# A change to a kernel

A Trainium2 kernel in raw Bass. Each change is traced through the code before it is run; then its result is given, and at the end why.

## The inputs

The reference program's inputs, by name, type and shape:

~~~text
L0_attn_x: float32 [1, 1024, 512]
L0_attn_wq_a: float32 [128, 512]
L0_attn_q_a_ln_w: float32 [128]
L0_attn_wq_b: float32 [4096, 128]
L0_attn_wkv_a: float32 [96, 512]
L0_attn_kv_a_ln_w: float32 [32]
L0_attn_wkv_b: float32 [6144, 32]
L0_attn_wo: float32 [512, 4096]
L0_ffn_gate_w: int32 [1376, 512]
L0_ffn_gate_s: float32 [1]
L0_ffn_up_w: int32 [1376, 512]
L0_ffn_up_s: float32 [1]
L0_ffn_down_w: int32 [512, 1376]
L0_ffn_down_s: float32 [1]
L0_c: float32 [1, 512]
L0_wmod: float32 [512, 3072]
~~~

## The kernel

This version passes the check below. Parts that the changes do not touch are left out, as marked.

~~~python
import concourse.bass as bass
from concourse import mybir
from concourse.alu_op_type import AluOpType as ALU
from contextlib import ExitStack
import math
import numpy as np
F32 = mybir.dt.float32
F32R = mybir.dt.float32r
BF16 = mybir.dt.bfloat16
I32 = mybir.dt.int32
ACT = mybir.ActivationFunctionType
AX = mybir.AxisListType
P = 128
S, D, H = 1024, 512, 32
R, L, HALF = 128, 32, 32
NOPE, VD = 64, 128
I = 1376
G, HG = 8, 4
KR = 2 * HALF + L
KD = D // P
NS = S // P
QB = 512
NQB = S // QB
# ... lines 24 to 28 left out
STEPS = [(qb, kt) for qb in range(NQB) for kt in range((qb + 1) * QB // P)]
# ... lines 30 to 32 left out
ROWS = R + KR + 2 * HALF
KV = R + 2 * HALF
MOD_ORDER = [1, 0, 4, 3, 2, 5]
def maxima_parts():
    parts = []
    for qt in range(NS):
        for lo in range(0, (qt + 1) * P, 512):
            w = min(512, (qt + 1) * P - lo)
            n = 512 // w
# ... lines 42 to 48 stand in the diff
    return (NOPE + 2 * HALF) ** -0.5 * m * m
def width(s):
    qb, kt = STEPS[s]
    return min(QB, (qb + 1) * QB - kt * P)
# ... lines 53 to 57 left out
NEXP = len(EXPS)
FIRST_EXP = [min(e for e in range(NEXP) if EXPS[e][0] == s) for s in range(NSTEP)]
LAST_EXP = [max(e for e in range(NEXP) if EXPS[e][0] == s) for s in range(NSTEP)]
# ... lines 61 to 67 stand in the diff
VALUES = [due(n, VALUE_LAG) for n in range(NUNIT)]
SUMS = [due(n, ADD_LAG) for n in range(NUNIT)]
LATE_VALUES = [s for n in range(NUNIT) for ago, s in VALUES[n] if ago]
LATE_SUMS = [s for n in range(NUNIT) for ago, s in SUMS[n] if ago]
def blocks_of(qb):
    return (qb + 1) * QB // P
class Signals:
    def __init__(self, sem):
        self.c, self.small, self.rope, self.tables, self.wa = (
            sem("c_loaded"), sem("small_loaded"), sem("rope_loaded"), sem("tables_loaded"), sem("wa_loaded"))
        self.x = [sem(f"x_tile{st}") for st in range(NS)]
        self.wm = [sem(f"wmod{n}_loaded") for n in range(6)]
        self.w, self.xr, self.wv = sem("weights_loaded"), sem("x_reloaded"), sem("wv_loaded")
        self.wo = [sem("wo_even_loaded"), sem("wo_odd_loaded")]
        self.const, self.one, self.silu, self.scb = sem("constants"), sem("bias_row"), sem("silu_c"), sem("scb")
        self.lnq, self.bias = sem("lnq_scaled"), sem("projection_bias")
        self.m, self.mc = sem("mod_products"), sem("mod_copied")
        self.mv, self.sq, self.rs, self.xn = sem("moments"), sem("roots"), sem("rstd"), sem("x_normal")
        self.wah, self.wal = sem("wa_high"), sem("wa_low")
        self.tr, self.hi, self.lo = sem("h_turned"), sem("h_high"), sem("h_low")
        self.pj, self.ss, self.rt, self.inv = sem("projected"), sem("squares"), sem("rms_roots"), sem("rms_inverse")
        self.cr, self.kr, self.t2 = sem("latents_read"), sem("key_made"), sem("latents_turned")
        self.qh, self.ql = sem("latents_high"), sem("latents_low")
        self.wf, self.wh, self.wl = sem("w_folded"), sem("w_high"), sem("w_low")
        self.side, self.free = sem("side_filled"), [sem(f"side_bank{b}_free") for b in range(3)]
        self.rp = sem("rotary_products")
        self.re, self.th, self.lh, self.tl = sem("rotated"), sem("rot_high"), sem("latent_high"), sem("rot_low")
        self.q = [[sem(f"q_half{hf}_sent{h}") for h in range(HG)] for hf in range(2)]
        self.nm, self.nd = sem("maxima_joined"), sem("maxima_sent")
# ... lines 97 to 110 left out
        self.st = [sem("stored_even"), sem("stored_odd")]
class Memory:
    def __init__(self, nc):
        self.nc = nc
        self.at = 16512
        take = self.take
        self.ident = take("ident", [P, P])
# ... lines 118 to 120 left out
        self.lnq = take("lnq", [P, 1])
        self.cT = take("cT", [P, KD])
        self.silu_c = take("silu_c", [P, KD])
        self.ffn_s = take("ffn_s", [P, 3])
        self.mod_col = take("mod_col", [P, 4, KD])
        self.eps = take("eps", [P, 2])
        moments = self.at
        self.NMa = take("NMa", [P, 2, HG, NS // 2])
# ... lines 129 to 134 stand in the diff
        self.Q = take("Q", [P, 2, 2, NQB, HG, QB], F32R)
        self.TQ = take("TQ", [P, 3, 2, S], F32R)
        wide = self.at
# ... lines 138 to 147 left out
        big = self.at
# ... lines 149 to 159 left out
        self.NM = take("NM", [HG * NS, P], F32R)
        self.identb = take("identb", [P, P], BF16)
        self.maskb = take("maskb", [P, P], BF16)
        self.at = wide
        self.WA = take("WA", [P, KD, ROWS])
        self.WAH = take("WAH", [P, KD, ROWS], F32R)
# ... lines 166 to 172 stand in the diff
        self.ms = take("ms", [P, 2, 2])
        self.rms = take("rms", [P, 2, 2])
# ... lines 175 to 185 stand in the diff
        self.DI = take("DI", [P, 2, D], I32)
        self.at = big
        self.AH = take("AH", [P, 2, G, P], F32R)
# ... lines 189 to 192 left out
        self.at = big
        self.DH = take("DH", [P, NCH, D], F32R)
        self.DL = take("DL", [P, NCH, D], F32R)
        self.at = rest
# ... lines 197 to 209 left out
        self.wmod = [self.PR[:, 0], self.PR[:, 1], late_mod[2], late_mod[0], late_mod[0], late_mod[1]]
# ... lines 211 to 217 left out
    def take(self, name, shape, dt=F32):
        size = 2 if dt == BF16 else 4
        for n in shape[1:]:
            size *= n
        offset = self.at
        self.at += (size + 31) // 32 * 32
        assert self.at <= 229344, name
        return self.nc.alloc_sbuf_tensor_at(name, shape, dt, offset=offset)
    def hidden_part(self, hl, b):
        whole = self.Q[:, b, hl].rearrange("p f h q -> p (f h q)")
        lo = whole.shape[1] // 2 if b == 0 else 0
# ... lines 229 to 231 left out
    def slot(self, s):
        qb, kt = STEPS[s]
# ... lines 234 to 236 left out
QUERY_PLACES = [(0.10, ("w", 0), 0.5), (0.105, ("w", 1), 0.15), (0.11, ("w", 2), 0.15), (0.26, ("even", 0), 1.2),
                (0.29, ("odd", 0), 1.2), (0.34, ("lat", 0), 0.7), (0.38, ("split", 0), 0.0),
                (0.47, ("even", 1), 1.2), (0.50, ("odd", 1), 1.2), (0.55, ("lat", 1), 0.7), (0.60, ("split", 1), 0.0)]
WINDOW_US = 57.0
SLACK = 0.04
# ... lines 242 to 271 stand in the diff
        places += [(0.15, ("den", w - 1, 1), 0.7), (0.16, ("inv", w - 1, 1), 0.8), (0.24, ("norm", w - 1, 1), 0.0)]
    places += [(0.42, ("den", w, 0), 0.7), (0.43, ("inv", w, 0), 0.8), (0.50, ("norm", w, 0), 0.0)]
    places.sort(key=lambda x: x[0])
    table = []
    free = 0.0
    for n in range(NUNIT):
        place = (n + 1) / NUNIT
# ... lines 279 to 286 stand in the diff
            names.append(name)
            free = max(free, place) + busy / WINDOW_US
        table.append(names)
    return table
# ... lines 291 to 297 stand in the diff
    for w in range(G):
        for names in TABLES[w]:
# ... lines 300 to 302 left out
TURN = side_turns()
DEN0 = {w: TURN[("den", w, 0)] for w in range(G)}
DEN1 = {w: TURN[("den", w, 1)] for w in range(G)}
def bank_of(turn):
    return 5 + turn % 3
def freed(key):
    return TURN[key] // 3 + 1
def sp_program(nc, t, out, M, S_):
    sp = nc.sync
    def wait_free(engine, key):
        engine.wait_ge(S_.free[TURN[key] % 3], freed(key))
    def load_mod(n):
        sp.dma_start(M.wmod[n], t["wmod"][MOD_ORDER[n]]).then_inc(S_.wm[n], 16)
    def load_weights(g):
        if g > 0:
            sp.wait_ge(S_.wl, g)
        sp.dma_start(M.WP[:], t["wq_pe"][g]).then_inc(S_.w, 16)
        sp.dma_start(M.WN[:].rearrange("p h r -> p (h r)"), t["wq_nope"][g]).then_inc(S_.w, 16)
        sp.dma_start(M.WK[:].rearrange("p h r -> p (h r)"), t["wk"][g]).then_inc(S_.w, 16)
    def send_queries(g, hf):
        cols = slice(hf * QB, hf * QB + QB)
        sp.wait_ge(S_.tl, 2 * g + hf + 1)
        if g > 1:
            sp.wait_ge(S_.sc, NEXP * (g - 2) + (FIRST_EXP[4] if hf == 0 else NEXP))
        for h in range(HG):
# ... lines 328 to 340 stand in the diff
        sp.dma_start(M.WO[m % 2], t["wo"][m].rearrange("p (h d) -> p h d", h=HG)).then_inc(S_.wo[m % 2], 16)
    def load_chunk(ch):
        b, m = ch % 2, P if ch < NC else IT
        for k, name in ((0, "gate_w"), (1, "up_w")):
            sp.dma_start(M.WI[:, b, k, :, 0:m], t[name][:, :, ch * P:ch * P + m]).then_inc(S_.fw[b], 16)
# ... lines 346 to 360 stand in the diff
    load_weights(1)
# ... lines 362 to 376 stand in the diff
            send_queries(w + 2, 0)
        if w == G - 2:
            for hf in range(2):
                for h in range(HG):
                    sp.wait_ge(S_.q[hf][h], 16 * G)
            sp.dma_start(M.x1, t["x"].rearrange("(n p) d -> p n d", p=P)).then_inc(S_.xr, 16)
            sp.dma_start(M.RE[:].rearrange("p a b -> p (a b)"), t["wv"]).then_inc(S_.wv, 16)
# ... lines 384 to 391 left out
    for ch in range(2, NCH):
        sp.wait_ge(S_.fl, ch - 1)
        sp.wait_ge(S_.fdl, ch - 1)
        load_chunk(ch)
# ... lines 396 to 402 stand in the diff
    pe = nc.tensor
    def mod_columns(n, dst):
        pe.wait_ge(S_.wm[n], 16)
        for d in range(KD):
            for k in range(KD):
                ins = pe.matmul(dst[:, d:d + 1], M.wmod[n][:, k, d * P:(d + 1) * P], M.silu_c[:, k:k + 1],
                                start=(k == 0), stop=(k == KD - 1))
        return ins
    def mod_rows(n, dst):
        pe.wait_ge(S_.wm[4 + n], 16)
        pe.wait_ge(S_.scb, 1)
        for k in range(KD):
            ins = pe.matmul(dst, M.scb[:, k, :], M.wmod[4 + n][:, k, :], start=(k == 0), stop=(k == KD - 1))
# ... lines 416 to 422 stand in the diff
    def turn_inputs(st):
        b = st % 2
        pe.wait_ge(S_.xn, st + 1)
# ... lines 426 to 432 stand in the diff
        pe.wait_ge(S_.hi, st + 1)
# ... lines 434 to 446 stand in the diff
        ins.then_inc(S_.pj, 1)
    def turn_latents(st):
        b = st % 2
        half = PS[:, 4, :]
        pe.wait_ge(S_.kr, st + 1)
        if st >= 1:
            pe.wait_ge(S_.ql, st)
        pe.transpose(half[:, 0:P], M.qn[:, b, :], M.ident[:])
        pe.transpose(half[0:KR, P:2 * P], M.key[:, b, :], M.ident[:]).then_inc(S_.t2, 1)
    def side_bank(turn):
        if turn >= 3:
            pe.wait_ge(S_.free[turn % 3], turn // 3)
        return PS[:, bank_of(turn), :]
    def fold_nope(g, i):
        bank = side_bank(TURN[("w", g, i)])
# ... lines 462 to 465 left out
    def project_queries(kind, g, hf):
        block = ("even", "odd", "lat").index(kind)
        cols = slice(hf * 512, hf * 512 + 512)
        bank = side_bank(TURN[(kind, g, hf)])
        pe.wait_ge(S_.wl, g + 1)
        if g == 0:
            pe.wait_ge(S_.ql, NS // 2 * (hf + 1))
# ... lines 473 to 475 left out
    def maxima_part(g, k):
        qt, lo, w, h0, n = PARTS[k]
        bank = side_bank(TURN[("part", g, k)])
        diagonal = (qt + 1) * P == lo + w
        qs = slice(qt % 4 * P, qt % 4 * P + P)
        for i in range(n):
            pe.wait_ge(S_.q[qt // 4][h0 + i], 16 * (g + 1))
            ins = pe.matmul(bank[:, i * w:(i + 1) * w], M.Q[0:KR, g % 2, 0, qt // 4, h0 + i, qs],
                            M.KH[0:KR, lo:lo + w], start=(i == 0), stop=(i == n - 1 and not diagonal))
        if diagonal:
# ... lines 486 to 500 stand in the diff
        for h in range(HG):
            ins = pe.matmul(bank[h * L:(h + 1) * L, :], M.ones[:], M.SUM[qb][:, h, :], start=True, stop=True)
        ins.then_inc(S_.side, 1)
    def fold_values(m):
        bank = side_bank(TURN[("fold", G - 1, m)])
# ... lines 506 to 510 left out
    def side(key):
        kind, g = key[0:2]
        if kind == "w":
            fold_nope(g, key[2])
        elif kind in ("even", "odd", "lat"):
            project_queries(kind, g, key[2])
# ... lines 517 to 523 stand in the diff
            mod_columns(key[2], side_bank(TURN[key])[:, 0:KD]).then_inc(S_.side, 1)
        elif kind == "modrow":
            mod_rows(key[2], side_bank(TURN[key])).then_inc(S_.side, 1)
        elif kind == "fold":
            fold_values(key[2])
    def scores(w, s, i):
        qb, kt = STEPS[s]
        e = FIRST_EXP[s] + i // 2
# ... lines 532 to 539 stand in the diff
        dst = PS[:, 2 * (turn % 2) + i % 2, :]
        diagonal = i == 0 and s in DIAGONALS
        pe.matmul(dst, M.KH[0:KR + 1, ks], M.Q[0:KR + 1, w % 2, 0, qb, :, qs], start=True, stop=False)
        pe.matmul(dst, M.KL[0:KR, ks], M.Q[0:KR, w % 2, 0, qb, :, qs], start=False, stop=False)
        ins = pe.matmul(dst, M.KH[0:KR, ks], M.Q[0:KR, w % 2, 1, qb, :, qs], start=False, stop=not diagonal)
# ... lines 545 to 548 left out
    def values(w, s):
        qb, kt = STEPS[s]
# ... lines 551 to 554 left out
        for h in range(HG):
            ins = pe.matmul(PS[h * L:(h + 1) * L, 4, QB - wd:QB], M.V[:, kt, :], M.slot(s)[:, h, 0:wd],
                            start=(kt == 0), stop=(kt == blocks_of(qb) - 1))
# ... lines 558 to 578 stand in the diff
    pe.wait_ge(S_.mask, 4)
    pe.wait_ge(S_.one, 1)
    for key in FIRST_QUERIES[1] + FIRST_MAXIMA:
# ... lines 582 to 612 left out
    for st in range(NS):
# ... lines 614 to 621 left out
        for w, hf in ((0, 0), (1, 0), (0, 1), (1, 1)) if ch == 0 else ((0, 0), (0, 1), (1, 0), (1, 1)):
# ... lines 623 to 649 left out
    for st in range(NS):
        down(st)
def act_program(nc, t, M, PS, S_):
# ... lines 653 to 656 left out
    def root(st):
        act.wait_ge(S_.mv, 2 * st + 2)
# ... lines 659 to 673 stand in the diff
        act.wait_ge(S_.pj, st + 1)
        if st >= 2:
            act.wait_ge(S_.cr, st - 1)
        act.activation(M.squares[:, b, 0:R], bank[:, 0:R], ACT.Square, scale=R ** -0.5,
# ... lines 678 to 681 left out
        act.activation(M.rms[:, b, :], M.ms[:, b, :], ACT.Sqrt, bias=M.eps[:, 0:1]).then_inc(S_.rt, 1)
    def latents_high(st):
# ... lines 684 to 688 left out
        act.activation(M.KH[0:KR, cols], half[0:KR, P:2 * P], ACT.Copy).then_inc(S_.qh, 1)
# ... lines 690 to 695 left out
        turn = TURN[(kind, g, hf)]
# ... lines 697 to 701 left out
        turn = TURN[("lat", g, hf)]
# ... lines 703 to 715 left out
    def side(key):
        if key[0] == "w" and key[2] == 2:
            weights_high(key[1])
        elif key[0] in ("even", "odd") and key[1] in HANDED:
            queries_copied(key[0], key[1], key[2])
        elif key[0] == "lat":
            latent_high(key[1], key[2])
        elif key[0] == "split":
            split_high(key[1], key[2])
    def exponentials(w, e):
        s, i, n = EXPS[e]
        qb, kt = STEPS[s]
        turn = NEXP * w + e
# ... lines 729 to 739 left out
        tiles = M.slot(s)[:, :, i * P:(i + n) * P].rearrange("p h (u q) -> p u h q", q=P)
        act.activation(tiles, banks, ACT.Exp).then_inc(S_.p, 1)
# ... lines 742 to 771 stand in the diff
            if i + 1 == EXPS[e][1] + EXPS[e][2]:
                exponentials(w, e)
# ... lines 774 to 779 left out
    def attn_high(st):
        act.wait_ge(S_.no, 2 * (G - 1) + st * P // QB + 1)
        if st >= 2:
            act.wait_ge(S_.y, st - 1)
        act.activation(M.AH[:, st % 2], M.attn[:, :, st * P:(st + 1) * P], ACT.Copy).then_inc(S_.ah, 1)
    def root2(st):
        b = st % 2
        act.wait_ge(S_.mv2, 2 * st + 2)
        act.activation(M.rstd[:, b:b + 1], M.mv[:, b, 1:2], ACT.Sqrt, bias=M.eps[:, 1:2]).then_inc(S_.sq2, 1)
    def modulate2(st):
# ... lines 790 to 793 left out
        for d in range(KD):
            ins = act.activation(M.full2[:, b, d, :], PS[:, 2 + b, d * P:(d + 1) * P], ACT.Identity,
                                 scale=M.mod_col[:, 2, d:d + 1], bias=M.mod_col[:, 3, d:d + 1])
# ... lines 797 to 800 left out
    for st in range(NS):
# ... lines 802 to 816 left out
    def silu_gate(ch):
# ... lines 818 to 821 left out
        act.activation(M.SG[0:m, :].rearrange("p (b n) -> p b n", b=2), PS[0:m, 4 * b:4 * b + 2, :], ACT.Silu,
                       scale=M.ffn_s[0:m, 0:1]).then_inc(S_.fsg, 1)
# ... lines 824 to 851 left out
    for st in range(1, NS):
        hidden_high(st, 0)
        hidden_high(st, 1)
def dve_program(nc, M, PS, S_):
    dve = nc.vector
    def moments(st):
        dve.wait_ge(S_.x[st], 16)
        dve.bn_stats(M.stats[:, st, :], M.x[:, st, :]).then_inc(S_.mv, 1)
        dve.wait_ge(S_.mv, 2 * st + 1)
        dve.bn_aggr(M.mv[:, st, :], M.stats[:, st, :]).then_inc(S_.mv, 1)
# ... lines 862 to 869 stand in the diff
        for k in range(KD):
            ins = dve.scalar_tensor_tensor(out=M.WAL[:, k, :], in0=M.WA[:, k, :], scalar=M.mod_col[:, 0, k:k + 1],
                                           in1=M.WAH[:, k, :].bitcast(F32), op0=ALU.mult, op1=ALU.subtract)
        ins.then_inc(S_.wal, 1)
    def shift_split():
        dve.wait_ge(S_.m, 3)
        dve.tensor_copy(M.bias[:, 0, :], PS[0:1, 5, 0:ROWS]).then_inc(S_.bias, 1)
        dve.wait_ge(S_.bias, 1)
# ... lines 878 to 885 stand in the diff
        dve.wait_ge(S_.rt, st + 1)
        dve.reciprocal(M.rms[:, b, :], M.rms[:, b, :]).then_inc(S_.inv, 1)
# ... lines 888 to 894 left out
        dve.scalar_tensor_tensor(out=M.key_parts(b)[:, 2], in0=bank[:, KV:KV + L], scalar=M.rms[:, b, 1:2],
                                 in1=M.lnkv[:], op0=ALU.mult, op1=ALU.mult).then_inc(S_.cr, 1)
    def latents_low(st):
# ... lines 898 to 902 left out
        dve.tensor_tensor(M.KL[0:KR, cols], half[0:KR, P:2 * P], M.KH[0:KR, cols].bitcast(F32),
                          ALU.subtract).then_inc(S_.ql, 1)
    def weights_folded(g, i):
        turn = TURN[("w", g, i)]
        h0, h1 = ((0, 2), (2, 3), (3, 4))[i]
        if i == 0:
            dve.wait_ge(S_.w, 48 * (g + 1))
            if g == 0:
                dve.wait_ge(S_.lnq, 1)
            if g > 0:
                dve.wait_ge(S_.wl, g)
            dve.tensor_scalar(M.WF[:, 0:2 * P], M.WP[:], M.lnq[:], None, ALU.mult).then_inc(S_.wf, 1)
        dve.wait_ge(S_.side, turn + 1)
        dve.tensor_scalar(M.WF[:, 2 * P + h0 * L:2 * P + h1 * L], PS[:, bank_of(turn), h0 * L:h1 * L], M.lnq[:], None,
                          ALU.mult).then_inc(S_.free[turn % 3], 1)
    def even(g, hf):
        turn = TURN[("even", g, hf)]
# ... lines 920 to 925 left out
        dve.tensor_tensor(M.RT[:, 3, :], PS[:, bank_of(turn), :], M.sin[:, cols], ALU.mult).then_inc(S_.free[turn % 3], 1)
    def odd(g, hf):
        turn = TURN[("odd", g, hf)]
        cols = slice(hf * 512, hf * 512 + 512)
# ... lines 930 to 939 stand in the diff
        turn = TURN[("lat", g, hf)]
        cols = slice(hf * 512, hf * 512 + 512)
        dve.wait_ge(S_.lh, 2 * g + hf + 1)
        dve.tensor_tensor(M.TQ[:, 2, 1, cols], PS[:, bank_of(turn), :], M.TQ[:, 2, 0, cols].bitcast(F32),
                          ALU.subtract).then_inc(S_.free[turn % 3], 1)
    def split_low_first(hf):
        cols = slice(hf * 512, hf * 512 + 512)
        dve.wait_ge(S_.free[TURN[("lat", 0, hf)] % 3], freed(("lat", 0, hf)))
        dve.wait_ge(S_.th, hf + 1)
        dve.tensor_tensor(M.TQ[:, 0:2, 1, cols], M.RE[:], M.TQ[:, 0:2, 0, cols].bitcast(F32),
                          ALU.subtract).then_inc(S_.tl, 1)
    def part_reduced(g, k):
        qt, lo, w, h0, n = PARTS[k]
        turn = TURN[("part", g, k)]
        dst = M.NMb[:, h0:h0 + n, qt % 4] if lo > 0 else M.NMa[:, qt // 4, h0:h0 + n, qt % 4]
        dve.wait_ge(S_.side, turn + 1)
        dve.tensor_reduce(dst, PS[:, bank_of(turn), 0:n * w].rearrange("p (h k) -> p h k", k=w), axis=AX.X, op=ALU.max,
                          negate=True).then_inc(S_.free[turn % 3], 1)
    def join(g):
# ... lines 959 to 971 stand in the diff
        dve.tensor_scalar(M.mod_col[:, key[2], :], PS[:, bank_of(turn), 0:KD], 1.0 if key[2] % 2 == 0 else 0.0, None,
                          ALU.add).then_inc(S_.free[turn % 3], 1)
    def gate_copied(key):
        turn = TURN[key]
        dve.wait_ge(S_.side, turn + 1)
        dve.tensor_copy((M.gate_a, M.gate_b)[key[2]][:], PS[:, bank_of(turn), :]).then_inc(S_.free[turn % 3], 1)
    def sums_copied(w, qb):
        turn = (DEN0, DEN1)[qb][w]
# ... lines 980 to 982 left out
        dve.transpose(M.RD[:], PS[:, bank_of(turn), :]).then_inc(S_.free[turn % 3], 1)
    def invert(w, qb):
        half = 2 * w + qb
        dve.wait_ge(S_.free[(DEN0, DEN1)[qb][w] % 3], freed(("den", w, qb)))
# ... lines 987 to 990 left out
    def fold_copied(m):
        turn = TURN[("fold", G - 1, m)]
# ... lines 993 to 997 left out
        dve.tensor_tensor(M.ML[:, m, :], PS[:, bank_of(turn), :], M.MH[:, m, :].bitcast(F32),
                          ALU.subtract).then_inc(S_.free[turn % 3], 1)
    def floor_gate(n):
        gate = (M.gate_a, M.gate_b)[n]
        size, twice = M.cos[:, 0:D], M.cos[:, D:2 * D]
        dve.scalar_tensor_tensor(out=size, in0=gate[:], scalar=-1.0, in1=gate[:], op0=ALU.mult, op1=ALU.max).then_inc(S_.gt, 1)
        dve.tensor_scalar(twice, gate[:], 0.0, 2.0, ALU.is_ge, ALU.mult).then_inc(S_.gt, 1)
# ... lines 1005 to 1007 left out
        dve.scalar_tensor_tensor(out=gate[:], in0=twice, scalar=-1.0, in1=size, op0=ALU.add, op1=ALU.mult).then_inc(S_.gt, 1)
        dve.wait_ge(S_.gt, 4 * n + 4)
    def side(key):
        kind, g = key[0:2]
        if kind == "w":
            weights_folded(g, key[2])
        elif kind == "even" and g not in HANDED:
            even(g, key[2])
        elif kind == "odd" and g not in HANDED:
# ... lines 1017 to 1030 stand in the diff
            gate_copied(key)
        elif kind == "den":
            sums_copied(g, key[2])
        elif kind == "inv":
            invert(g, key[2])
        elif kind == "fold":
            fold_copied(key[2])
        elif kind == "gate":
            floor_gate(key[2])
    def add(w, s):
        qb, kt = STEPS[s]
# ... lines 1042 to 1044 left out
        if kt == 1:
            dve.wait_ge(S_.pv, NSTEP * w + s)
        if NADD * w + j > 0:
# ... lines 1048 to 1078 stand in the diff
            dve.wait_ge(S_.tables, 32)
            for key in FIRST_QUERIES[0]:
                side(key)
    for k in range(KD):
        ins = dve.tensor_scalar(M.scb[:, k, :].rearrange("p (n l) -> p n l", l=L),
                                M.ones[:].unsqueeze(1).broadcast_to([P, P // L, L]), M.silu_c[:, k:k + 1], None, ALU.mult)
    ins.then_inc(S_.scb, 1)
    for key in FIRST_QUERIES[1] + FIRST_MAXIMA:
# ... lines 1087 to 1125 left out
    for st in range(NS):
# ... lines 1127 to 1181 left out
    for st in range(NS):
# ... lines 1183 to 1186 left out
def pool_program(nc, M, S_):
    pool = nc.gpsimd
    pool.memset(M.ident[:], 0.0).then_inc(S_.const, 1)
# ... lines 1190 to 1196 left out
    pool.memset(M.KH[KR:KR + 1, :].bitcast(F32), 1.0).then_inc(S_.one, 1)
    pool.wait_ge(S_.one, 1)
    pool.memset(M.oner[:].bitcast(F32), 1.0).then_inc(S_.one, 1)
    pool.wait_ge(S_.one, 2)
    pool.memset(M.identb[:], 0.0).then_inc(S_.mask, 1)
    pool.memset(M.maskb[:], 0.0).then_inc(S_.mask, 1)
    pool.wait_ge(S_.mask, 2)
    pool.affine_select(out=M.identb[:], in_=M.identb[:], compare_op=ALU.not_equal, fill=1.0, base=0,
                       pattern=[[-1, P]], channel_multiplier=1).then_inc(S_.mask, 1)
# ... lines 1206 to 1217 stand in the diff
        pool.wait_ge(S_.cr, st + 1)
        pool.tensor_copy(M.V[:, st, :], M.key_parts(b)[:, 2])
        pool.tensor_tensor(M.key_parts(b)[:, 0:2], rot[:, 0], rot[:, 1], ALU.add).then_inc(S_.kr, 1)
    def weights_low(g):
        pool.wait_ge(S_.wh, g + 1)
        pool.tensor_tensor(M.WL[:], M.WF[:], M.WH[:].bitcast(F32), ALU.subtract).then_inc(S_.wl, 1)
    def rotate(g, hf):
        half = 2 * g + hf
        for kind in ("even", "odd"):
            pool.wait_ge(S_.free[TURN[(kind, g, hf)] % 3], freed((kind, g, hf)))
        pool.wait_ge(S_.tl, half)
        pool.tensor_tensor(M.RE[:, 0, :], M.RT[:, 0, :], M.RT[:, 1, :], ALU.subtract).then_inc(S_.re, 1)
        pool.tensor_tensor(M.RE[:, 1, :], M.RT[:, 2, :], M.RT[:, 3, :], ALU.add).then_inc(S_.re, 1)
    def rotate_even(g, hf):
        cols = slice(hf * 512, hf * 512 + 512)
        half = 2 * (g - 1) + hf
        pool.wait_ge(S_.free[TURN[("even", g, hf)] % 3], freed(("even", g, hf)))
        pool.tensor_tensor(M.RT[:, 3, :], M.RT[:, 0, :], M.sin[:, cols], ALU.mult).then_inc(S_.rp, 1)
        pool.wait_ge(S_.rp, 4 * half + 1)
        pool.tensor_tensor(M.RT[:, 0, :], M.RT[:, 0, :], M.cos[:, cols], ALU.mult).then_inc(S_.rp, 1)
    def rotate_odd(g, hf):
# ... lines 1239 to 1245 left out
        pool.wait_ge(S_.tl, 2 * g + hf)
        pool.tensor_tensor(M.RE[:, 0, :], M.RT[:, 0, :], M.RT[:, 1, :], ALU.subtract).then_inc(S_.re, 1)
        pool.tensor_tensor(M.RE[:, 1, :], M.RT[:, 2, :], M.RT[:, 3, :], ALU.add).then_inc(S_.re, 1)
    def split_low(g, hf):
        cols = slice(hf * 512, hf * 512 + 512)
        pool.wait_ge(S_.free[TURN[("lat", g, hf)] % 3], freed(("lat", g, hf)))
        pool.wait_ge(S_.th, 2 * g + hf + 1)
        pool.tensor_tensor(M.TQ[:, 0:2, 1, cols], M.RE[:], M.TQ[:, 0:2, 0, cols].bitcast(F32),
                           ALU.subtract).then_inc(S_.tl, 1)
    def normalise(w, qb):
        pool.wait_ge(S_.o, 2 * w + qb + 1)
        pool.wait_ge(S_.rd, 2 * (2 * w + qb + 1))
        pool.tensor_tensor(M.out_of(w, qb), M.out_of(w, qb), M.RD[:], ALU.mult).then_inc(S_.no, 1)
    def side(key):
        kind, g = key[0:2]
        if kind == "w" and key[2] == 2:
            weights_low(g)
        elif kind == "even" and g in HANDED:
# ... lines 1264 to 1286 stand in the diff
                side(name)
    normalise(G - 1, 1)
    pool.wait_ge(S_.xr, 16)
    for st in range(NS):
        pool.wait_ge(S_.yr, st + 1)
        pool.tensor_tensor(M.x1[:, st, :], M.x1[:, st, :], M.Y[:, st % 2], ALU.add).then_inc(S_.yg, 1)
        if st > 0:
            pool.wait_ge(S_.hi2, st)
            cols = slice((st - 1) * P, st * P)
            pool.tensor_tensor(M.h2L[:, :, cols], M.full2[:, (st - 1) % 2], M.h2H[:, :, cols].bitcast(F32),
                               ALU.subtract).then_inc(S_.lo2, 1)
    pool.wait_ge(S_.hi2, NS)
    cols = slice((NS - 1) * P, NS * P)
    pool.tensor_tensor(M.h2L[:, :, cols], M.full2[:, (NS - 1) % 2], M.h2H[:, :, cols].bitcast(F32),
                       ALU.subtract).then_inc(S_.lo2, 1)
    for st in range(NS):
# ... lines 1303 to 1307 left out
def build(nc, t, out):
    with ExitStack() as top:
        S_ = Signals(lambda name: top.enter_context(nc.semaphore(name)))
        PS = top.enter_context(nc.psum_tensor("PS", [P, 8, 512], F32))
        M = Memory(nc)
# ... lines 1313 to 1318 left out
def rotary_tables():
# ... lines 1320 to 1323 left out
    hi = high + 0.001 if low == high else float(high)
# ... lines 1325 to 1330 left out
def kernel(**inputs):
# ... lines 1332 to 1339 left out
    wa = np.concatenate([a["L0_attn_wq_a"], kpe[0::2], kpe[1::2], ckv, kpe[1::2], kpe[0::2]], 0)
    chunks = lambda w: w.T.reshape(KD, P, -1).transpose(1, 0, 2)
    t = {
# ... lines 1343 to 1347 left out
        "lnkv": np.tile(a["L0_attn_kv_a_ln_w"], (P, 1)),
        "ffn_s": np.tile(np.concatenate([a["L0_ffn_gate_s"], a["L0_ffn_up_s"], a["L0_ffn_down_s"]]), (P, 1)),
# ... lines 1350 to 1372 left out
~~~

## The check

Each version is built for the chip and then run in the instruction-level simulator with its race detector on. The run must end, and the outputs must be finite and agree with the reference within bounds. A version can fail by a data race, a semaphore race, a deadlock, NaN or inf, wrong values, a read of memory that it has not written, or a refusal by the build. The simulator fills memory that was never written with NaN and refuses most reads of bytes that still belong to an earlier tile.

## Change 1, to the kernel above

~~~diff
--- before.py
+++ after.py
@@ -42,7 +42,6 @@
             parts += [(qt, lo, w, h, n) for h in range(0, HG, n)]
     return sorted(parts, key=lambda part: (part[0] >= NS // 2, part[3] + part[4]))
 PARTS = maxima_parts()
-FIRST = sum(part[0] < NS // 2 for part in PARTS)
 HANDED = (1, 2)
 def softmax_scale():
     m = 0.1 * math.log(128.0) + 1.0
@@ -61,7 +60,6 @@
 DIAGONALS = [s for s in range(NSTEP) if first_tile(s) == STEPS[s][1]]
 UNITS = [(s, i) for s in range(NSTEP) for i in range(units_of(s))]
 NUNIT = len(UNITS)
-NUNIT_FIRST = sum(STEPS[s][0] == 0 for s, i in UNITS)
 VALUE_LAG, ADD_LAG = 3, 2
 def due(n, lag):
     return [((n - lag) // NUNIT * -1, s) for s in range(NSTEP) if UNITS.index((s, units_of(s) - 1)) == (n - lag) % NUNIT]
@@ -129,6 +127,7 @@
         self.NMb = take("NMb", [P, HG, NS // 2])
         self.at = moments
         self.stats = take("stats", [P, NS, 6])
+        self.shift = take("shift", [P, NS])
         self.mv = take("mv", [P, NS, 2])
         self.rstd = take("rstd", [P, NS])
         queries = self.at
@@ -166,7 +165,6 @@
         self.WAL = take("WAL", [P, KD, ROWS], F32R)
         self.bias = take("bias", [1, 2, ROWS], F32R)
         self.oner = take("oner", [1, P], F32R)
-        self.xn = take("xn", [P, 2, D])
         self.rope_k = take("rope_k", [P, NS, 2, 2 * HALF])
         self.lnkv = take("lnkv", [P, L])
         self.squares = take("squares", [P, 2, R + L])
@@ -175,11 +173,14 @@
         self.qn = take("qn", [P, 2, R])
         self.rot = take("rot", [P, 2, 2, 2 * HALF])
         self.key = take("key", [P, 2, KR])
+        low_early = take("low_early", [P, NS // 2, KD, P], F32R)
         assert self.at <= rest
+        self.at = big + 4 * 2 * HG * QB
+        low_late = take("low_late", [P, NS // 2, KD, P], F32R)
+        self.hL = [low_early[:, st] for st in range(NS // 2)] + [low_late[:, st] for st in range(NS // 2)]
         self.at = queries + 4 * 2 * S * HG
         self.x = take("x_in", [P, NS, D])
-        self.hH = take("hH", [P, 4, KD, P], F32R)
-        self.hL = take("hL", [P, 4, KD, P], F32R)
+        self.hH = take("hH", [P, NS, KD, P], F32R)
         assert self.at <= queries + 4 * 4 * S * HG
         self.at = late
         self.WI = take("WI", [P, 2, 2, KD, P], I32)
@@ -242,30 +243,21 @@
 def maxima_places(begin, end):
     cost = [0.14 + w * n / 960 for _, _, w, _, n in PARTS]
     places = [(begin + (end - begin) * sum(cost[:k]) / sum(cost), ("part", k), cost[k]) for k in range(len(PARTS))]
-    return places + [(end + 0.02, ("join",), 0.1), (end + 0.07, ("rows", 1), 0.3)]
+    return places + [(end + 0.02, ("join",), 0.1), (end + 0.07, ("rows",), 0.3)]
 def group_places(g, places):
     return [(place, (name[0], g) + name[1:], 0.0 if name[0] in ("even", "odd") and g in HANDED else busy)
             for place, name, busy in places]
-def opening_places():
-    opened = NUNIT_FIRST / NUNIT
-    parts = range(FIRST, len(PARTS))
-    places = [(opened * 0.9 * (k - FIRST) / len(parts), ("part", 0, k), 0.0) for k in parts]
-    places += group_places(1, [(opened * 1.45 * place, name, 0.0) for place, name, _ in QUERY_PLACES])
-    return places + [(opened * 0.92, ("join", 0), 0.0), (opened * 0.98, ("rows", 0, 1), 0.0)]
 def window_table(w):
     places = []
     if w == G - 1:
         places += group_places(w, [(0.06 + 0.1 * m, ("fold", m), 1.3) for m in range(G)])
         places += group_places(w, [(0.3 + 0.3 * n, ("gate", n), 2.5) for n in range(2)])
-    elif w == 0:
-        places += opening_places()
-        places += group_places(1, maxima_places(0.29, 0.93))
-        places += group_places(2, [(0.25 + 0.7 * place, name, busy) for place, name, busy in QUERY_PLACES])
-        places += group_places(0, [(0.50, ("modrow", 0), 0.7), (0.62, ("modrow", 1), 0.7), (0.75, ("mod", 2), 0.2)])
     else:
         places += group_places(w + 1, maxima_places(0.04, 0.78))
         if w < G - 2:
             places += group_places(w + 2, QUERY_PLACES)
+    if w == 0:
+        places += [(0.55, ("modrow", 0, 0), 0.7), (0.65, ("modrow", 0, 1), 0.7), (0.72, ("mod", 0, 2), 0.2)]
     if w == 1:
         places.append((0.1, ("mod", w, 3), 0.2))
     if w > 0:
@@ -279,8 +271,6 @@
         for ago, s in SUMS[n]:
             if s in ADDS:
                 free = max(free, place) + (HG * width(s) / 960 + 0.07) / WINDOW_US
-        if w == 0 and n < NUNIT_FIRST:
-            free = place
         names = []
         while places and (n == NUNIT - 1 or max(places[0][0], free - SLACK) <= place):
             _, name, busy = places.pop(0)
@@ -291,7 +281,8 @@
 TABLES = [window_table(w) for w in range(G)]
 FIRST_FOLDS = [("w", 0, i) for i in range(3)]
 FIRST_QUERIES = [[(kind, 0, hf) for kind in ("even", "odd", "lat", "split")] for hf in range(2)]
-FIRST_MAXIMA = [("part", 0, k) for k in range(FIRST)] + [("rows", 0, 0)]
+FIRST_MAXIMA = [key for _, key, _ in sorted(group_places(0, maxima_places(0.04, 0.84)) + group_places(1, QUERY_PLACES),
+                                            key=lambda x: x[0])]
 BANKED = ("w", "even", "odd", "lat", "part", "rows", "den", "fold", "mod", "modrow")
 def side_turns():
     order = FIRST_FOLDS + FIRST_QUERIES[0] + FIRST_QUERIES[1] + FIRST_MAXIMA
@@ -328,13 +319,9 @@
             sp.dma_start(M.Q[0:KR, g % 2, :, hf, h, :].bitcast(F32),
                          M.TQ[h * L:(h + 1) * L, :, :, cols].bitcast(F32)).then_inc(S_.q[hf][h], 16)
     def send_maxima(g):
-        wait_free(sp, ("rows", g, 1))
+        wait_free(sp, ("rows", g))
         sp.dma_start(M.Q[KR:KR + 1, g % 2, 0].rearrange("p f h (n q) -> p (f h n) q", q=P).bitcast(F32),
                      M.NM[:].bitcast(F32)).then_inc(S_.nd, 16)
-    def send_first_maxima(hf):
-        wait_free(sp, ("rows", 0, hf))
-        sp.dma_start(M.Q[KR:KR + 1, 0, 0, hf].rearrange("p h (n q) -> p (h n) q", q=P).bitcast(F32),
-                     M.NM[hf * HG * NS // 2:(hf + 1) * HG * NS // 2, :].bitcast(F32)).then_inc(S_.nd, 16)
     def load_wo(m):
         if m >= 2:
             sp.wait_ge(S_.side, TURN[("fold", G - 1, m - 2)] + 1)
@@ -346,15 +333,15 @@
         sp.dma_start(M.DI[0:m, b, :], t["down_w"][ch * P:ch * P + m, :]).then_inc(S_.fw[b], 16)
     xt = t["x"].rearrange("(n p) d -> p n d", p=P)
     sp.dma_start(M.cT[:], t["c"]).then_inc(S_.c, 16)
-    load_mod(0)
-    load_mod(1)
-    sp.dma_start(M.WA[:], t["wa"]).then_inc(S_.wa, 16)
     for st in range(NS):
         sp.dma_start(M.x[:, st, :], xt[:, st, :]).then_inc(S_.x[st], 16)
-        if st == 1:
-            sp.dma_start(M.rope_k[:], t["rope_k"]).then_inc(S_.rope, 16)
-            for dst, name in ((M.lnq, "lnq"), (M.lnkv, "lnkv"), (M.ffn_s, "ffn_s")):
-                sp.dma_start(dst[:], t[name]).then_inc(S_.small, 16)
+        if st == 3:
+            load_mod(1)
+    load_mod(0)
+    sp.dma_start(M.WA[:], t["wa"]).then_inc(S_.wa, 16)
+    sp.dma_start(M.rope_k[:], t["rope_k"]).then_inc(S_.rope, 16)
+    for dst, name in ((M.lnq, "lnq"), (M.lnkv, "lnkv"), (M.ffn_s, "ffn_s")):
+        sp.dma_start(dst[:], t[name]).then_inc(S_.small, 16)
     load_weights(0)
     sp.dma_start(M.cos[:], t["cos"]).then_inc(S_.tables, 16)
     sp.dma_start(M.sin[:], t["sin"]).then_inc(S_.tables, 16)
@@ -362,15 +349,16 @@
     sp.wait_ge(S_.one, 1)
     send_queries(0, 0)
     send_queries(0, 1)
-    send_first_maxima(0)
     send_queries(1, 0)
-    send_first_maxima(1)
+    send_maxima(0)
     for w in range(G):
         if w < G - 2:
             load_weights(w + 2)
         if w < G - 1:
             send_queries(w + 1, 1)
         if w == 0:
+            for n in (4, 5, 2):
+                load_mod(n)
             sp.wait_ge(S_.side, TURN[("modrow", 0, 0)] + 1)
             load_mod(3)
         if w < G - 2:
@@ -396,7 +384,7 @@
     for st in range(NS):
         sp.wait_ge(S_.ot, st + 1)
         sp.dma_start(out[st * P:(st + 1) * P, :], M.OT[:, st % 2]).then_inc(S_.st[st % 2], 16)
-    sp.wait_ge(S_.nd, 16 * (G + 1))
+    sp.wait_ge(S_.nd, 16 * G)
     for b in range(2):
         sp.wait_ge(S_.st[b], 16 * NS // 2)
 def pe_program(nc, M, PS, S_):
@@ -416,7 +404,7 @@
         return ins
     def shift_projected():
         pe.wait_ge(S_.wa, 16)
-        pe.wait_ge(S_.mc, 2)
+        pe.wait_ge(S_.mc, 1)
         for k in range(KD):
             ins = pe.matmul(PS[0:1, 5, 0:ROWS], M.mod_col[:, 1, k:k + 1], M.WA[:, k, :], start=(k == 0), stop=(k == KD - 1))
         ins.then_inc(S_.m, 1)
@@ -426,7 +414,7 @@
         if st >= 2:
             pe.wait_ge(S_.lo, st - 1)
         for d in range(KD):
-            ins = pe.transpose(PS[:, b, d * P:(d + 1) * P], M.xn[:, b, d * P:(d + 1) * P], M.ident[:])
+            ins = pe.transpose(PS[:, b, d * P:(d + 1) * P], M.x[:, st, d * P:(d + 1) * P], M.ident[:])
         ins.then_inc(S_.tr, 1)
     def project_inputs(st):
         b = st % 2
@@ -434,13 +422,12 @@
         pe.wait_ge(S_.wah, 1)
         if st >= 2:
             pe.wait_ge(S_.cr, st - 1)
-        for n, (h, w) in enumerate(((M.hH, M.WAH), (M.hH, M.WAL), (M.hL, M.WAH))):
-            if n == 1:
+        pe.wait_ge(S_.lo, st + 1)
+        for n, (h, w) in enumerate(((M.hH[:, st], M.WAH), (M.hL[st], M.WAH), (M.hH[:, st], M.WAL))):
+            if n == 2:
                 pe.wait_ge(S_.wal, 1)
-            if n == 2:
-                pe.wait_ge(S_.lo, st + 1)
             for k in range(KD):
-                pe.matmul(PS[:, 2 + b, 0:ROWS], h[:, st % 4, k, :], w[:, k, :], start=(n == 0 and k == 0), stop=False)
+                pe.matmul(PS[:, 2 + b, 0:ROWS], h[:, k, :], w[:, k, :], start=(n == 0 and k == 0), stop=False)
         pe.wait_ge(S_.bias, 2)
         for hl in range(2):
             ins = pe.matmul(PS[:, 2 + b, 0:ROWS], M.oner[:], M.bias[:, hl, :], start=False, stop=hl == 1)
@@ -486,15 +473,10 @@
             corner = bank[:, 0:n * w].rearrange("p (h k) -> p h k", k=w)[:, :, w - P:]
             ins = pe.matmul(corner, M.identb[:], M.maskb[:].unsqueeze(1).broadcast_to([P, n, P]), start=False, stop=True)
         ins.then_inc(S_.side, 1)
-    def maxima_rows(g, hf):
-        bank = side_bank(TURN[("rows", g, hf)])
-        if hf == 0:
-            for k in range(FIRST - 3, FIRST):
-                pe.wait_ge(S_.free[TURN[("part", g, k)] % 3], freed(("part", g, k)))
-        else:
-            pe.wait_ge(S_.nm, g + 1)
-        shown = M.NMa[:, 0:hf + 1].rearrange("p f h n -> p (f h n)")
-        pe.transpose(bank[0:(hf + 1) * HG * NS // 2, 0:P], shown, M.ident[:]).then_inc(S_.side, 1)
+    def maxima_rows(g):
+        bank = side_bank(TURN[("rows", g)])
+        pe.wait_ge(S_.nm, g + 1)
+        pe.transpose(bank[0:HG * NS, 0:P], M.NMa[:].rearrange("p f h n -> p (f h n)"), M.ident[:]).then_inc(S_.side, 1)
     def denominator(w, qb):
         bank = side_bank((DEN0, DEN1)[qb][w])
         pe.wait_ge(S_.ad, NADD * w + (3 if qb == 0 else NADD))
@@ -517,7 +499,7 @@
         elif kind == "part":
             maxima_part(g, key[2])
         elif kind == "rows":
-            maxima_rows(g, key[2])
+            maxima_rows(g)
         elif kind == "den":
             denominator(g, key[2])
         elif kind == "mod":
@@ -532,8 +514,8 @@
         turn = NEXP * w + e
         if i % 2 == 0 and turn >= 2:
             pe.wait_ge(S_.p, turn - 1)
-        if i == 0 and (s == 0 or w == 0 and kt == 0):
-            pe.wait_ge(S_.nd, 16 * (w + 2 if w > 0 else qb + 1))
+        if s == 0 and i == 0:
+            pe.wait_ge(S_.nd, 16 * (w + 1))
         ks = slice(kt * P, (kt + 1) * P)
         q0 = (first_tile(s) + i) * P - qb * QB
         qs = slice(q0, q0 + P)
@@ -558,21 +540,22 @@
         ins.then_inc(S_.pv, 1)
     pe.wait_ge(S_.const, 5)
     pe.wait_ge(S_.silu, 1)
-    for n in range(2):
-        mod_columns(n, PS[:, 6 + n, 0:KD]).then_inc(S_.m, 1)
-    turn_inputs(0)
-    shift_projected()
-    turn_inputs(1)
+    for st in range(NS):
+        turn_inputs(st)
+        if st == 1:
+            mod_columns(1, PS[:, 7, 0:KD]).then_inc(S_.m, 1)
+        if st == 5:
+            mod_columns(0, PS[:, 6, 0:KD]).then_inc(S_.m, 1)
+        if st == 6:
+            shift_projected()
     for st in range(NS + 2):
         if st < NS:
             project_inputs(st)
-        if st + 2 < NS:
-            turn_inputs(st + 2)
-        if st == 3:
+        if 0 <= st - 2 < NS:
+            turn_latents(st - 2)
+        if st == 1:
             for key in FIRST_FOLDS:
                 side(key)
-        if 0 <= st - 2 < NS:
-            turn_latents(st - 2)
         if st == NS - 2:
             for key in FIRST_QUERIES[0]:
                 side(key)
@@ -659,15 +642,17 @@
         act.activation(M.rstd[:, st:st + 1], M.mv[:, st, 1:2], ACT.Sqrt, bias=M.eps[:, 1:2]).then_inc(S_.sq, 1)
     def weights_modulated():
         act.wait_ge(S_.wa, 16)
-        act.wait_ge(S_.mc, 1)
+        act.wait_ge(S_.mc, 2)
         for k in range(KD):
             ins = act.activation(M.WAH[:, k, :], M.WA[:, k, :], ACT.Copy, scale=M.mod_col[:, 0, k:k + 1])
         ins.then_inc(S_.wah, 1)
+    def normalise_input(st):
+        act.wait_ge(S_.rs, 2 * st + 2)
+        act.activation(M.x[:, st, :], M.x[:, st, :], ACT.Identity, scale=M.rstd[:, st:st + 1],
+                       bias=M.shift[:, st:st + 1]).then_inc(S_.xn, 1)
     def h_high(st):
         act.wait_ge(S_.tr, st + 1)
-        if st >= 4:
-            act.wait_ge(S_.pj, st - 3)
-        act.activation(M.hH[:, st % 4].rearrange("p k n -> p (k n)"), PS[:, st % 2, :], ACT.Copy).then_inc(S_.hi, 1)
+        act.activation(M.hH[:, st].rearrange("p k n -> p (k n)"), PS[:, st % 2, :], ACT.Copy).then_inc(S_.hi, 1)
     def roots(st):
         b = st % 2
         bank = PS[:, 2 + b, :]
@@ -742,30 +727,28 @@
     def empty(w, qb):
         act.wait_ge(S_.pv, NSTEP * w + (4 if qb == 0 else NSTEP))
         act.activation(M.out_of(w, qb), PS[:, 4, :], ACT.Copy).then_inc(S_.o, 1)
+    root(0)
+    for st in range(NS + 1):
+        if st + 1 < NS:
+            root(st + 1)
+        if st < NS:
+            normalise_input(st)
+        if st > 0:
+            h_high(st - 1)
     weights_modulated()
-    root(0)
-    root(1)
-    h_high(0)
     for st in range(NS + 2):
-        if st + 1 < NS:
-            h_high(st + 1)
-        if st + 2 < NS:
-            root(st + 2)
         if st < NS:
             roots(st)
         if 0 <= st - 2 < NS:
             latents_high(st - 2)
-        if st == 3:
+        if st == 1:
             for key in FIRST_FOLDS:
                 side(key)
         if st == NS - 2:
             for key in FIRST_QUERIES[0]:
                 side(key)
-    for key in FIRST_QUERIES[1]:
+    for key in FIRST_QUERIES[1] + FIRST_MAXIMA:
         side(key)
-    act.wait_ge(S_.ql, NS)
-    for n in (4, 5, 2):
-        act.dma_start(M.wmod[n], t["wmod"][MOD_ORDER[n]]).then_inc(S_.wm[n], 16)
     for w in range(G):
         for n, (s, i) in enumerate(UNITS):
             e = FIRST_EXP[s] + i // 2
@@ -862,8 +845,11 @@
     def inverse_root(st):
         dve.wait_ge(S_.sq, st + 1)
         dve.reciprocal(M.rstd[:, st:st + 1], M.rstd[:, st:st + 1]).then_inc(S_.rs, 1)
+        dve.wait_ge(S_.rs, 2 * st + 1)
+        dve.tensor_scalar(M.shift[:, st:st + 1], M.mv[:, st, 0:1], M.rstd[:, st:st + 1], -1.0, ALU.mult,
+                          ALU.mult).then_inc(S_.rs, 1)
     def mod_first(n):
-        dve.wait_ge(S_.m, n + 1)
+        dve.wait_ge(S_.m, 2 - n)
         dve.tensor_scalar(M.mod_col[:, n, :], PS[:, 6 + n, 0:KD], 1.0 if n == 0 else 0.0, None, ALU.add).then_inc(S_.mc, 1)
     def weights_rest():
         dve.wait_ge(S_.wah, 1)
@@ -878,8 +864,8 @@
         dve.tensor_tensor(M.bias[:, 1, :], PS[0:1, 5, 0:ROWS], M.bias[:, 0, :].bitcast(F32), ALU.subtract).then_inc(S_.bias, 1)
     def h_low(st):
         dve.wait_ge(S_.hi, st + 1)
-        dve.tensor_tensor(M.hL[:, st % 4].rearrange("p k n -> p (k n)"), PS[:, st % 2, :],
-                          M.hH[:, st % 4].rearrange("p k n -> p (k n)").bitcast(F32), ALU.subtract).then_inc(S_.lo, 1)
+        dve.tensor_tensor(M.hL[st].rearrange("p k n -> p (k n)"), PS[:, st % 2, :],
+                          M.hH[:, st].rearrange("p k n -> p (k n)").bitcast(F32), ALU.subtract).then_inc(S_.lo, 1)
     def scale(st):
         b = st % 2
         bank = PS[:, 2 + b, :]
@@ -930,10 +916,10 @@
         dve.wait_ge(S_.side, turn + 1)
         dve.tensor_tensor(M.RT[:, 1, :], PS[:, bank_of(turn), :], M.sin[:, cols], ALU.mult)
         dve.tensor_tensor(M.RT[:, 2, :], PS[:, bank_of(turn), :], M.cos[:, cols], ALU.mult).then_inc(S_.free[turn % 3], 1)
-        if g == 0:
-            dve.wait_ge(S_.free[turn % 3], freed(("odd", g, hf)))
-            if hf == 1:
-                dve.wait_ge(S_.tl, 1)
+        if (g, hf) == (0, 1):
+            for kind in ("even", "odd"):
+                dve.wait_ge(S_.free[TURN[(kind, g, hf)] % 3], freed((kind, g, hf)))
+            dve.wait_ge(S_.tl, 1)
             dve.tensor_tensor(M.RE[:, 0, :], M.RT[:, 0, :], M.RT[:, 1, :], ALU.subtract).then_inc(S_.re, 1)
             dve.tensor_tensor(M.RE[:, 1, :], M.RT[:, 2, :], M.RT[:, 3, :], ALU.add).then_inc(S_.re, 1)
     def latent(g, hf):
@@ -959,13 +945,12 @@
         for k in (len(PARTS) - 3, len(PARTS) - 2, len(PARTS) - 1):
             dve.wait_ge(S_.free[TURN[("part", g, k)] % 3], freed(("part", g, k)))
         dve.tensor_tensor(M.NMa[:, 1], M.NMa[:, 1], M.NMb[:], ALU.min).then_inc(S_.nm, 1)
-    def rows_copied(g, hf):
-        turn = TURN[("rows", g, hf)]
-        rows = (hf + 1) * HG * NS // 2
+    def rows_copied(g):
+        turn = TURN[("rows", g)]
         dve.wait_ge(S_.side, turn + 1)
-        if g + hf > 0:
-            dve.wait_ge(S_.nd, 16 * (g + 1) if g > 0 else 16)
-        dve.tensor_copy(M.NM[0:rows, :], PS[0:rows, bank_of(turn), 0:P]).then_inc(S_.free[turn % 3], 1)
+        if g > 0:
+            dve.wait_ge(S_.nd, 16 * g)
+        dve.tensor_copy(M.NM[:], PS[0:HG * NS, bank_of(turn), 0:P]).then_inc(S_.free[turn % 3], 1)
     def mod_copied(key):
         turn = TURN[key]
         dve.wait_ge(S_.side, turn + 1)
@@ -1017,14 +1002,14 @@
             odd(g, key[2])
         elif kind == "lat":
             latent(g, key[2])
-        elif kind == "split" and g == 0:
+        elif kind == "split" and (g, key[2]) == (0, 1):
             split_low_first(key[2])
         elif kind == "part":
             part_reduced(g, key[2])
         elif kind == "join":
             join(g)
         elif kind == "rows":
-            rows_copied(g, key[2])
+            rows_copied(g)
         elif kind == "mod":
             mod_copied(key)
         elif kind == "modrow":
@@ -1048,31 +1033,29 @@
             dve.wait_ge(S_.ad, NADD * w + j)
         sums = M.SUM[qb][:, :, QB - wd:QB]
         dve.tensor_tensor(sums, sums, M.slot(s)[:, :, 0:wd], ALU.add).then_inc(S_.ad, 1)
+    moments(0)
+    moments(1)
+    for st in range(NS):
+        inverse_root(st)
+        if st + 2 < NS:
+            moments(st + 2)
+        if st > 0:
+            h_low(st - 1)
+        if st == 3:
+            mod_first(1)
     mod_first(0)
-    mod_first(1)
-    moments(0)
-    inverse_root(0)
-    moments(1)
+    h_low(NS - 1)
     weights_rest()
-    inverse_root(1)
-    h_low(0)
     shift_split()
     dve.wait_ge(S_.small, 48)
     dve.tensor_scalar(M.lnq[:], M.lnq[:], softmax_scale(), None, ALU.mult).then_inc(S_.lnq, 1)
-    moments(2)
     dve.wait_ge(S_.rope, 16)
     for st in range(NS + 2):
-        if st + 2 < NS:
-            inverse_root(st + 2)
-        if st + 1 < NS:
-            h_low(st + 1)
-        if st + 3 < NS:
-            moments(st + 3)
         if st < NS:
             scale(st)
         if 0 <= st - 2 < NS:
             latents_low(st - 2)
-        if st == 3:
+        if st == 1:
             for key in FIRST_FOLDS:
                 side(key)
         if st == NS - 2:
@@ -1206,12 +1189,6 @@
     pool.affine_select(out=M.maskb[:], in_=M.maskb[:], compare_op=ALU.is_ge, fill=MASKED, base=0,
                        pattern=[[-1, P]], channel_multiplier=1).then_inc(S_.mask, 1)
     pool.wait_ge(S_.mask, 4)
-    def normalise_input(st):
-        pool.wait_ge(S_.rs, st + 1)
-        if st >= 2:
-            pool.wait_ge(S_.tr, st - 1)
-        pool.tensor_scalar(M.xn[:, st % 2, :], M.x[:, st, :], M.mv[:, st, 0:1], M.rstd[:, st:st + 1],
-                           ALU.subtract, ALU.mult).then_inc(S_.xn, 1)
     def keys(st):
         b = st % 2
         rot = M.rot[:, b].rearrange("p r (c n) -> p r c n", c=2)
@@ -1264,23 +1241,23 @@
             rotate_even(g, key[2])
         elif kind == "odd" and g in HANDED:
             rotate_odd(g, key[2])
-        elif kind == "odd" and g > 0:
+        elif kind == "odd" and (g, key[2]) != (0, 1):
             rotate(g, key[2])
-        elif kind == "split" and g > 0:
+        elif kind == "split" and (g, key[2]) != (0, 1):
             split_low(g, key[2])
         elif kind == "norm":
             normalise(g, key[2])
-    normalise_input(0)
-    normalise_input(1)
-    for st in range(NS + 2):
-        if st + 2 < NS:
-            normalise_input(st + 2)
-        if st < NS:
-            keys(st)
-        if st == 3:
+    for st in range(NS):
+        keys(st)
+        if st == 1:
             for key in FIRST_FOLDS:
                 side(key)
-    pool.wait_ge(S_.tables, 32)
+        if st == NS - 2:
+            pool.wait_ge(S_.tables, 32)
+            for key in FIRST_QUERIES[0]:
+                side(key)
+    for key in FIRST_QUERIES[1] + FIRST_MAXIMA:
+        side(key)
     for w in range(G):
         for n in range(NUNIT):
             for name in TABLES[w][n]:
~~~

### Trace

1. The hunks in order.
- FIRST and NUNIT_FIRST go. `shift` [P,NS] is added beside the moments. `xn` goes.
- `low_early` and `low_late` (4 tiles each) form `hL`, and `hH` grows from 4 to NS tiles.
- The schedule drops `opening_places`. `rows` loses its half index. FIRST_MAXIMA holds all parts, join and rows of group 0 plus the queries of group 1.
- SP: one `send_maxima(0)`, a new load order, wmod 4, 5 and 2 loaded from SP in window 0, final `nd` 16*G.
- PE: `mc` wait 1, transposes read `M.x`, all turns come before projections, one rows transpose, folds at st==1, scores wait `nd` 16*(w+1).
- ACT: normalises x in place, `mc` wait 2, runs FIRST_MAXIMA.
- DVE: `shift` column, `mod_first` waits 2-n, half (0,1) alone keeps DVE rotation.
- Pool: loses `normalise_input`, gains half (0,0) and the first lists.

2. Input space. Q takes 2*2*2*4*512*4 = 65536 bytes. `x` starts at queries+32768 and takes 16384; `hH` takes 8*4*128*4 = 16384. The sum is exactly queries+65536, so the assertion holds with equality. Both lie over Q[:,1], first written by `send_queries(1, 0)` after `tl` >= 3. That count follows both group 0 halves, hence every input projection.

3. Where do the low parts lie? `low_early` takes 8192 bytes where `xn` took 4096, so the wide list goes from 29120 to 33216 bytes. `assert self.at <= rest` guards it, but the line defining `rest` is left out. `low_late` begins at big+16384. The two mod matrices `PR[:, 0]` and `PR[:, 1]` take 8192 each; an offset of two such slots fits PR standing at `big`, though that line is left out. `shift` adds 32 bytes to all later offsets; the total cannot be formed.

4. Does `shift` collide? The stats, shift, mv and rstd blocks start at 0, 192, 224 and 288. NMa and NMb cover 0 to 192, thus only stats, which the same DVE has consumed (`mv` is waited for downstream) before any `part_reduced`.

5. Normalisation, st=0. DVE raises `rs` to 1 with the reciprocal, waits for 1, writes -mean*rstd and raises it to 2; ACT waits for 2. At st=7 the values are 15 and 16. The ACT result is x*rstd - mean*rstd, the same function as before. `[P,1]` scale and bias pointers are legal for ACTIVATE. DVE waits for its own reciprocal, which matters because the Trainium skill's Vector engine page says DRAIN does not protect a same-engine read after write. In-place x is safe: `rs` follows bn_aggr, which follows bn_stats.

6. Can the turning loop jam? ACT trip st issues root(st+1), normalise(st), h_high(st-1). root(st+1) needs moments(st+1), issued at DVE trip st-1 before its h_low(st-2). That h_low needs h_high(st-2), from ACT trip st-1. PE turn 6 needs `lo` 5, given by h_low(4) at DVE trip 5. DVE trip 3 waits `m` 1, raised by PE after turn 1. Turn 7 needs `lo` 6, from h_low(5) in DVE trip 6. No cycle appears.

7. Modulation counts. PE computes column set 1 first (bank 7, m=1), then set 0 (bank 6, m=2), then shift (bank 5, m=3). `2 - n` gives 1 for n=1 and 2 for n=0. `mc` 1 then means set 1, which shift_projected reads; `mc` 2 means set 0, which weights_modulated reads. All counts match their data.

8. Folds moved to st==1 use turns 0 to 2, banks 5 to 7, without a free wait. Could they overwrite undrained banks? PE has already done project_inputs(1), which waits `bias` 2 (bank 5 read) and `wah` 1 (behind `mc` 2, banks 6 and 7 read). Weights come from unconditional loads, and `lnq` is scaled before DVE's loop. The order is closed.

9. Projection: `hi` and `lo` st+1 precede reads of tile st. Each tile has its own hH and hL storage, so removing the `pj` reuse wait loses nothing. WAL is waited for before n=2. Start is only at n=0,k=0, and the three products remain.

10. Half (0,0) now belongs to Pool. Pool reaches it after keys(6), needing `cr` 7 from scale(6), which DVE issues before its own sides. Pool raises `re` to 2, ACT split_high follows, Pool split_low raises `tl` to 1. DVE odd(0,1) waits `tl` 1 before writing RE and raises `re` to 4; split_low_first(1) then gives `tl` 2. Each increment is ordered after the earlier one.

11. Does even(0,1) on DVE overwrite RT while Pool still reads it for (0,0)? The deciding lines 920 to 925 are left out. The same function must already follow a Pool reader at even(g,1) for g >= 3. Nothing printed shows a hole, and this stays a residual doubt.

12. Group 1 in FIRST_MAXIMA. `load_weights(1)` precedes the sends. All four engines walk the same list. `send_queries(1, 0)` needs `tl` 3, from ("split",1,0). `send_maxima(0)` waits for rows(0), whose PE transpose waits `nm` 1. SP then loads weights(2) at `wl` 2 and sends (1,1) at `tl` 4, all supplied before window 0's first scores. Parts of group 1 wait for q 32, which these sends supply.

13. `nd`: one increment of 16 per group; scores need 16*(w+1), rows_copied(g) needs 16*g, the end needs 128. NM has HG*NS = 32 rows, and the transpose fills 32. The counts agree.

14. Late mod loads: SP issues 4, 5, 2 after `tl` 4, later than the old `ql` NS point. modrow 0 at 0.55 waits wm[4]; load_mod(3) waits that turn before reusing late_mod[0]. PE needs nothing from SP between them that SP has yet to give: half (2,1) needs q of (1,1), already sent. The keys ("modrow",0,n) and ("mod",0,2) have the old shape.

15. Weighing. All printed waits close. The riskiest new access is Pool's reading of RT and RE for half (0,0) beside DVE's half (0,1); RE is closed by `dve.wait_ge(S_.tl, 1)`. What stays open is the unseen wait in `even` and the unseen value of `rest`. The forecast is a pass, with a race at that handover as the next most likely result and a space refusal behind it.

Verdict before the run: it passes the check (chance of passing: 77 in 100).

### Result

The version failed with a data race.

~~~text
RaceCondition: Single-core race (core 0)
READ(oner_93) without proper synchronization with prior op WRITE(oner_93) which is Pool instruction #12, but this READ is only synchronized with Pool instructions through #10.
Prior Instruction I-1462 :  PL Memset wait:S[bias_row]>=1 out=[dt.float32@oner_93_set:[[128, 1], [1, 128]]] mode=Const constant=1065353216  update:S[bias_row]++1
Current Instruction I-3598 :  PE Matmult wait:S[projection_bias]>=2 out=[dt.float32@PS_set+1024:[[4096, 128], [1, 288]]] in=[dt.float32r@bias_92_set:[[576, 1], [1, 288]], dt.float32r@oner_93_set:[[128, 1], [1, 128]]] start_tensor_calc=False stop_tensor_calc=False tile_size=(32, 128) tile_position=(0, 0) 
~~~

## Trying a fix

The message sets the Pool memset of `oner` (#12), which waits `bias_row` >= 1 and raises it to 2, against a PE matmul reading `oner` behind `projection_bias` >= 2. PE is ordered after Pool only through #10. `bias` 2 comes from DVE's split of bank 5 and says nothing of Pool. In the kernel before, `normalise_input` stood on Pool after this memset, so `turn_inputs`' wait for `xn` also covered `oner`. The change moves that function to ACT, and `xn` loses this meaning; PE's own `one` wait stands later and asks only for 1. PE needs `one` >= 2 before the bias products. `project_inputs` is the right place, since earlier turns need no `oner`. `identb`, `maskb` and the ones row of `KH` keep printed PE waits.

~~~diff
--- before.py
+++ after.py
@@ -430,4 +430,5 @@
                 pe.matmul(PS[:, 2 + b, 0:ROWS], h[:, k, :], w[:, k, :], start=(n == 0 and k == 0), stop=False)
         pe.wait_ge(S_.bias, 2)
+        pe.wait_ge(S_.one, 2)
         for hl in range(2):
             ins = pe.matmul(PS[:, 2 + b, 0:ROWS], M.oner[:], M.bias[:, hl, :], start=False, stop=hl == 1)
~~~

Pool raises `one` to 2 after its own wait for 1, with no dependence on PE's projections, so the new wait orders the `oner` read and cannot close a cycle. The two increments stay ordered and no storage moves. The remaining risk is a second fault behind this one: the left-out waits in `even` must keep half (0,1) from overwriting `RT` while Pool reads half (0,0), and `low_late` rests on an unseen layout. A pass is more likely than not. Chance of passing: 77 in 100.

The patched version passed the check.

The run confirms that the wait for `one` at 2 closes the reported race and that no second fault shows under this check; the patched version was not run on a chip. It cures the fault: the wait stands before the `oner` products, after the larger ones, and gives up no part of the change. One wait before PE's projection loop would also do, since `oner` is written once. The left-out waits in `even` stay unseen.

## Why change 1 failed

The deciding rule is that a read of bytes which another engine wrote needs a chain of waits that leads back to the write. It comes from the message and from the Trainium skill's page "Trainium Architecture — The Big Picture", which says that engines synchronise only through semaphores. Before the change Pool reached `normalise_input` through `pool.wait_ge(S_.one, 2)`, and that ordered the write. A chip has no such order in the failing version either. The memset is likely over long before the read, but nothing guarantees it (not run).

The trace in hindsight. Step 9 was incomplete, though what it states holds. It checked hH, hL and WAL, but not the two closing matmuls, `ins = pe.matmul(PS[:, 2 + b, 0:ROWS], M.oner[:], M.bias[:, hl, :], start=False, stop=hl == 1)`. It assumed without saying so that `oner` was ready. Step 5 followed the moved normalisation only for its own operands and for `rs`. It did not ask what else Pool's old increment of `xn` had ordered, although step 1 had noted that Pool loses `normalise_input`. A search of the printed PE code for `S_.one` would have shown the gap.

Step 15's "All printed waits close" is therefore false. The race that it ranked next, at the rotation handover, is not the reported one. The patched version keeps that handover unchanged, and the check reports no fault there.

To carry over. When the producer of a semaphore moves from one engine to another, list every write and read that the old engine had made before that increment. Check that each later use of the written bytes on another engine, and each later overwrite of the bytes read, is still ordered after them, directly or through other waits. Start with constants set once, such as `oner`, which have no wait of their own at the reader.
